# Moving one more field pair's products with the kept pairs to row units: new row schedule, one fewer reduction round, and dense-feature placement in the last bank

A Trainium2 kernel in raw Bass, reviewed for correctness before it was run.

## The reference

~~~python
import numpy as np
import jax
import jax.numpy as jnp
def _softmax(x, axis=-1):
    return jax.nn.softmax(x, axis=axis)
def _gelu(x):
    return jax.nn.gelu(x, approximate=True)
def _silu(x):
    return jax.nn.silu(x)
def _sigmoid(x):
    return jax.nn.sigmoid(x)
def _layernorm(x, axis=-1, eps=1e-05):
    m = jnp.mean(x, axis=axis, keepdims=True)
    v = jnp.var(x, axis=axis, keepdims=True)
    return (x - m) / jnp.sqrt(v + eps)
def _scatter_add(tgt, idx, src, axis=0):
    return tgt.at[idx].add(src)
def _segment_sum(src, seg, n):
    return jax.ops.segment_sum(src, seg, n)
kernel_name = 'mk_dlrm_tower_d1_rec_r8_516cde'
def setup_inputs(seed: int=0):
    np.random.seed(seed)
    _w = jnp.asarray
    def _rec_inputs():
        import jax
        import jax.numpy as jnp
        _tk = jax.random.key(seed)
        dense_ctx = jax.random.normal(jax.random.fold_in(_tk, 190), (512, 16), jnp.float32)
        ids = jnp.stack([jax.random.randint(jax.random.fold_in(_tk, 200 + f), (512,), 0, v, jnp.int32) for f, v in enumerate([1000, 1000, 1250, 1000, 1000, 125000, 12500, 1000, 12500, 125000, 125000, 12500, 1000, 1000, 1250, 1250, 12500, 1000, 12500, 12500, 1250, 1000, 1000, 1000, 12500, 1250, 1000, 1250, 1000, 1000, 1000, 1000, 1000, 1000, 1250, 1250, 1000, 1000, 12500, 1000])], axis=1)
        tbl_0 = 0.05 * jax.random.normal(jax.random.fold_in(_tk, 500 + 0), (1000, 64), jnp.float32)
        tbl_1 = 0.05 * jax.random.normal(jax.random.fold_in(_tk, 500 + 1), (1000, 64), jnp.float32)
        tbl_2 = 0.05 * jax.random.normal(jax.random.fold_in(_tk, 500 + 2), (1250, 64), jnp.float32)
        tbl_3 = 0.05 * jax.random.normal(jax.random.fold_in(_tk, 500 + 3), (1000, 64), jnp.float32)
        tbl_4 = 0.05 * jax.random.normal(jax.random.fold_in(_tk, 500 + 4), (1000, 64), jnp.float32)
        tbl_5 = 0.05 * jax.random.normal(jax.random.fold_in(_tk, 500 + 5), (125000, 64), jnp.float32)
        tbl_6 = 0.05 * jax.random.normal(jax.random.fold_in(_tk, 500 + 6), (12500, 64), jnp.float32)
        tbl_7 = 0.05 * jax.random.normal(jax.random.fold_in(_tk, 500 + 7), (1000, 64), jnp.float32)
        tbl_8 = 0.05 * jax.random.normal(jax.random.fold_in(_tk, 500 + 8), (12500, 64), jnp.float32)
        tbl_9 = 0.05 * jax.random.normal(jax.random.fold_in(_tk, 500 + 9), (125000, 64), jnp.float32)
        tbl_10 = 0.05 * jax.random.normal(jax.random.fold_in(_tk, 500 + 10), (125000, 64), jnp.float32)
        tbl_11 = 0.05 * jax.random.normal(jax.random.fold_in(_tk, 500 + 11), (12500, 64), jnp.float32)
        tbl_12 = 0.05 * jax.random.normal(jax.random.fold_in(_tk, 500 + 12), (1000, 64), jnp.float32)
        tbl_13 = 0.05 * jax.random.normal(jax.random.fold_in(_tk, 500 + 13), (1000, 64), jnp.float32)
        tbl_14 = 0.05 * jax.random.normal(jax.random.fold_in(_tk, 500 + 14), (1250, 64), jnp.float32)
        tbl_15 = 0.05 * jax.random.normal(jax.random.fold_in(_tk, 500 + 15), (1250, 64), jnp.float32)
        tbl_16 = 0.05 * jax.random.normal(jax.random.fold_in(_tk, 500 + 16), (12500, 64), jnp.float32)
        tbl_17 = 0.05 * jax.random.normal(jax.random.fold_in(_tk, 500 + 17), (1000, 64), jnp.float32)
        tbl_18 = 0.05 * jax.random.normal(jax.random.fold_in(_tk, 500 + 18), (12500, 64), jnp.float32)
        tbl_19 = 0.05 * jax.random.normal(jax.random.fold_in(_tk, 500 + 19), (12500, 64), jnp.float32)
        tbl_20 = 0.05 * jax.random.normal(jax.random.fold_in(_tk, 500 + 20), (1250, 64), jnp.float32)
        tbl_21 = 0.05 * jax.random.normal(jax.random.fold_in(_tk, 500 + 21), (1000, 64), jnp.float32)
        tbl_22 = 0.05 * jax.random.normal(jax.random.fold_in(_tk, 500 + 22), (1000, 64), jnp.float32)
        tbl_23 = 0.05 * jax.random.normal(jax.random.fold_in(_tk, 500 + 23), (1000, 64), jnp.float32)
        tbl_24 = 0.05 * jax.random.normal(jax.random.fold_in(_tk, 500 + 24), (12500, 64), jnp.float32)
        tbl_25 = 0.05 * jax.random.normal(jax.random.fold_in(_tk, 500 + 25), (1250, 64), jnp.float32)
        tbl_26 = 0.05 * jax.random.normal(jax.random.fold_in(_tk, 500 + 26), (1000, 64), jnp.float32)
        tbl_27 = 0.05 * jax.random.normal(jax.random.fold_in(_tk, 500 + 27), (1250, 64), jnp.float32)
        tbl_28 = 0.05 * jax.random.normal(jax.random.fold_in(_tk, 500 + 28), (1000, 64), jnp.float32)
        tbl_29 = 0.05 * jax.random.normal(jax.random.fold_in(_tk, 500 + 29), (1000, 64), jnp.float32)
        tbl_30 = 0.05 * jax.random.normal(jax.random.fold_in(_tk, 500 + 30), (1000, 64), jnp.float32)
        tbl_31 = 0.05 * jax.random.normal(jax.random.fold_in(_tk, 500 + 31), (1000, 64), jnp.float32)
        tbl_32 = 0.05 * jax.random.normal(jax.random.fold_in(_tk, 500 + 32), (1000, 64), jnp.float32)
        tbl_33 = 0.05 * jax.random.normal(jax.random.fold_in(_tk, 500 + 33), (1000, 64), jnp.float32)
        tbl_34 = 0.05 * jax.random.normal(jax.random.fold_in(_tk, 500 + 34), (1250, 64), jnp.float32)
        tbl_35 = 0.05 * jax.random.normal(jax.random.fold_in(_tk, 500 + 35), (1250, 64), jnp.float32)
        tbl_36 = 0.05 * jax.random.normal(jax.random.fold_in(_tk, 500 + 36), (1000, 64), jnp.float32)
        tbl_37 = 0.05 * jax.random.normal(jax.random.fold_in(_tk, 500 + 37), (1000, 64), jnp.float32)
        tbl_38 = 0.05 * jax.random.normal(jax.random.fold_in(_tk, 500 + 38), (12500, 64), jnp.float32)
        tbl_39 = 0.05 * jax.random.normal(jax.random.fold_in(_tk, 500 + 39), (1000, 64), jnp.float32)
        _rk = jax.random.fold_in(_tk, 7)
        W_top1 = 0.0354441 * jax.random.normal(jax.random.fold_in(_tk, 801), (796, 512), jnp.float32)
        W_top2 = 0.0441942 * jax.random.normal(jax.random.fold_in(_tk, 802), (512, 256), jnp.float32)
        W_top3 = 0.0625 * jax.random.normal(jax.random.fold_in(_tk, 803), (256, 1), jnp.float32)
        b_top1 = jnp.zeros((512,), jnp.float32)
        b_top2 = jnp.zeros((256,), jnp.float32)
        return (dense_ctx, ids, tbl_0, tbl_1, tbl_2, tbl_3, tbl_4, tbl_5, tbl_6, tbl_7, tbl_8, tbl_9, tbl_10, tbl_11, tbl_12, tbl_13, tbl_14, tbl_15, tbl_16, tbl_17, tbl_18, tbl_19, tbl_20, tbl_21, tbl_22, tbl_23, tbl_24, tbl_25, tbl_26, tbl_27, tbl_28, tbl_29, tbl_30, tbl_31, tbl_32, tbl_33, tbl_34, tbl_35, tbl_36, tbl_37, tbl_38, tbl_39, W_top1, b_top1, W_top2, b_top2, W_top3)
    dense_ctx, ids, tbl_0, tbl_1, tbl_2, tbl_3, tbl_4, tbl_5, tbl_6, tbl_7, tbl_8, tbl_9, tbl_10, tbl_11, tbl_12, tbl_13, tbl_14, tbl_15, tbl_16, tbl_17, tbl_18, tbl_19, tbl_20, tbl_21, tbl_22, tbl_23, tbl_24, tbl_25, tbl_26, tbl_27, tbl_28, tbl_29, tbl_30, tbl_31, tbl_32, tbl_33, tbl_34, tbl_35, tbl_36, tbl_37, tbl_38, tbl_39, W_top1, b_top1, W_top2, b_top2, W_top3 = _rec_inputs()
    def _L0_rec_setup():
        import jax, jax.numpy as jnp
        import numpy as np
        def _pair_indices(num_fields):
            i_idx, j_idx = np.triu_indices(num_fields, k=1)
            return (jnp.asarray(i_idx), jnp.asarray(j_idx))
        key = jax.random.key(seed)
        k1, k2 = jax.random.split(key)
        B, F, D = (256, 40, 64)
        P = F * (F - 1) // 2
        x = jax.random.normal(k1, (B, F, D), dtype=jnp.float32)
        W = jax.random.normal(k2, (P, D, D), dtype=jnp.float32) * (1.0 / np.sqrt(D))
        return {'x': x, 'W': W}
    _L0_rec_all = _L0_rec_setup()
    _L0_rec_in = {k: v for k, v in _L0_rec_all.items() if k in ('W',)}
    del _L0_rec_all
    return {'dense_ctx': dense_ctx, 'ids': ids, 'tbl_0': tbl_0, 'tbl_1': tbl_1, 'tbl_2': tbl_2, 'tbl_3': tbl_3, 'tbl_4': tbl_4, 'tbl_5': tbl_5, 'tbl_6': tbl_6, 'tbl_7': tbl_7, 'tbl_8': tbl_8, 'tbl_9': tbl_9, 'tbl_10': tbl_10, 'tbl_11': tbl_11, 'tbl_12': tbl_12, 'tbl_13': tbl_13, 'tbl_14': tbl_14, 'tbl_15': tbl_15, 'tbl_16': tbl_16, 'tbl_17': tbl_17, 'tbl_18': tbl_18, 'tbl_19': tbl_19, 'tbl_20': tbl_20, 'tbl_21': tbl_21, 'tbl_22': tbl_22, 'tbl_23': tbl_23, 'tbl_24': tbl_24, 'tbl_25': tbl_25, 'tbl_26': tbl_26, 'tbl_27': tbl_27, 'tbl_28': tbl_28, 'tbl_29': tbl_29, 'tbl_30': tbl_30, 'tbl_31': tbl_31, 'tbl_32': tbl_32, 'tbl_33': tbl_33, 'tbl_34': tbl_34, 'tbl_35': tbl_35, 'tbl_36': tbl_36, 'tbl_37': tbl_37, 'tbl_38': tbl_38, 'tbl_39': tbl_39, 'W_top1': W_top1, 'b_top1': b_top1, 'W_top2': W_top2, 'b_top2': b_top2, 'W_top3': W_top3, 'L0_rec_W': _L0_rec_in['W']}
def reference(dense_ctx, ids, tbl_0, tbl_1, tbl_2, tbl_3, tbl_4, tbl_5, tbl_6, tbl_7, tbl_8, tbl_9, tbl_10, tbl_11, tbl_12, tbl_13, tbl_14, tbl_15, tbl_16, tbl_17, tbl_18, tbl_19, tbl_20, tbl_21, tbl_22, tbl_23, tbl_24, tbl_25, tbl_26, tbl_27, tbl_28, tbl_29, tbl_30, tbl_31, tbl_32, tbl_33, tbl_34, tbl_35, tbl_36, tbl_37, tbl_38, tbl_39, W_top1, b_top1, W_top2, b_top2, W_top3, L0_rec_W):
    import jax
    import jax.numpy as jnp
    def _L0_rec_ref(x, W):
        import jax, jax.numpy as jnp
        import numpy as np
        def _pair_indices(num_fields):
            i_idx, j_idx = np.triu_indices(num_fields, k=1)
            return (jnp.asarray(i_idx), jnp.asarray(j_idx))
        B, F, D = x.shape
        i_idx, j_idx = _pair_indices(F)
        vi = x[:, i_idx, :]
        vj = x[:, j_idx, :]
        viW = jnp.einsum('bpd,pde->bpe', vi, W)
        out = jnp.einsum('bpe,bpe->bp', viW, vj)
        return out
    e = jnp.stack([tbl_0[ids[:, 0]], tbl_1[ids[:, 1]], tbl_2[ids[:, 2]], tbl_3[ids[:, 3]], tbl_4[ids[:, 4]], tbl_5[ids[:, 5]], tbl_6[ids[:, 6]], tbl_7[ids[:, 7]], tbl_8[ids[:, 8]], tbl_9[ids[:, 9]], tbl_10[ids[:, 10]], tbl_11[ids[:, 11]], tbl_12[ids[:, 12]], tbl_13[ids[:, 13]], tbl_14[ids[:, 14]], tbl_15[ids[:, 15]], tbl_16[ids[:, 16]], tbl_17[ids[:, 17]], tbl_18[ids[:, 18]], tbl_19[ids[:, 19]], tbl_20[ids[:, 20]], tbl_21[ids[:, 21]], tbl_22[ids[:, 22]], tbl_23[ids[:, 23]], tbl_24[ids[:, 24]], tbl_25[ids[:, 25]], tbl_26[ids[:, 26]], tbl_27[ids[:, 27]], tbl_28[ids[:, 28]], tbl_29[ids[:, 29]], tbl_30[ids[:, 30]], tbl_31[ids[:, 31]], tbl_32[ids[:, 32]], tbl_33[ids[:, 33]], tbl_34[ids[:, 34]], tbl_35[ids[:, 35]], tbl_36[ids[:, 36]], tbl_37[ids[:, 37]], tbl_38[ids[:, 38]], tbl_39[ids[:, 39]]], axis=1)
    z = _L0_rec_ref(e, L0_rec_W)
    z = z.reshape(z.shape[0], -1)
    h = jnp.concatenate([z, dense_ctx], axis=1)
    h = jnp.maximum(h @ W_top1 + b_top1, 0.0)
    h = jnp.maximum(h @ W_top2 + b_top2, 0.0)
    y = h @ W_top3
    return y
_drawn_inputs = setup_inputs
def setup_inputs(seed=0):
    import zlib
    import numpy as np
    out = dict(_drawn_inputs(seed))
    spreads = {'b_top1': (0.0, 0.1), 'b_top2': (0.0, 0.1)}
    factors = {}
    for name, (base, spread) in spreads.items():
        noise = np.random.default_rng([zlib.crc32(name.encode()), seed]).standard_normal(out[name].shape)
        drawn = base * np.exp(spread * noise) if base else spread * noise
        out[name] = jnp.asarray(drawn.astype(out[name].dtype))
    for name, factor in factors.items():
        out[name] = (out[name] * factor).astype(out[name].dtype)
    return out
~~~

## The kernel before

This version passed the check below.

~~~python
from contextlib import ExitStack
import numpy as np
import concourse.bass as bass
from concourse import mybir
ALU = mybir.AluOpType
ACT = mybir.ActivationFunctionType
F32 = mybir.dt.float32
I32 = mybir.dt.int32
P = 128
B = 512
BT = B // P
F = 40
D = 64
NP = F // 2
N_DENSE = 16
N1, N2 = 512, 256
M1, M2 = N1 // P, N2 // P
ONE_HOT_PAIRS = (0, 2, 4, 6)
ONE_HOT_FIELDS = (0, 1, 3, 4, 7, 12, 13, 17)
TABLE_ROWS = 1000
TK = 8
KEPT = ((1, 3, 5, 7), (8, 9, 10, 11))
KEPT_PAIRS = KEPT[0] + KEPT[1]
ROWS_FROM = (9, 16)
ROW_PROD_SLOTS = (4, 2)
ROW_W_SLOTS = 2
ROW_SUMS = 16
ROW_EVERY = (2.5, 1.8)
CHUNK = 8
W_SLOTS = 4
Y_SLOTS = 3
G_UNITS = 8
ROW_SLOTS = 4
ROUND = 4
ROW_LAG = 2
BANK_ROUNDS = 8
SUM_LAG = 3
MIX_SLOTS = 2
LEAD = 5
EARLY_JOBS = {0: [("look", 0), ("look", 2), ("turn", 1)], 3: [("look", 4), ("turn", 3)], 11: [("turn", 5)],
              16: [("look", 6)]}
EARLY_PAIRS = 7
TK_STEP = 2
TK_STEPS = TK // TK_STEP
ROWS_AT = {0: [(n, i) for n in range(2) for i in range(TK_STEPS)] + [(2, 0), (2, 1)], 1: [(2, 2)], 2: [(2, 3)],
           4: [(3, 0)], 7: [(3, 1)], 10: [(3, 2)], 13: [(3, 3)]}
PARTIAL_PAIRS = 2
PARTIAL_EVERY = 4
SPACER = 128
PACED_FROM = 12
def plan_order():
    one_hot, others = list(ONE_HOT_FIELDS), [f for f in range(F) if f not in ONE_HOT_FIELDS]
    return [(one_hot if p // 2 in ONE_HOT_PAIRS else others).pop(0) for p in range(F)]
ORDER = plan_order()
GATHERED = [k for k in range(NP) if k not in ONE_HOT_PAIRS]
def plan_units():
    units = []
    for k in range(1, NP):
        own = [("cross", m, k) for m in range(k) if not any(k >= ROWS_FROM[q] and m in KEPT[q] for q in range(2))]
        if k % 4 == 3:
            own.insert(min(k, 6), ("inner", k // 4))
        units += own
    start = units.index(("cross", 0, ROWS_FROM[0]))
    before_pool = units.index(("cross", 0, ROWS_FROM[1])) - start
    behind = [[] for _ in units]
    for i in range(BT * (NP - ROWS_FROM[0])):
        k, bt = ROWS_FROM[0] + i // BT, i % BT
        at = ROW_EVERY[0] * i
        if at > before_pool:
            at = before_pool + ROW_EVERY[1] * (i - before_pool / ROW_EVERY[0])
        behind[max(start + int(at), units.index(("cross", 0, k)) + 2 * bt)].append(("rows", k, bt, 0))
    for k in range(ROWS_FROM[1], NP):
        for bt in range(BT):
            behind[units.index(("cross", 0, k)) + 2 * bt + 1].append(("rows", k, bt, 1))
    units = [u for unit, more in zip(units, behind) for u in [unit] + more]
    return units, {k: units.index(("cross", 0, k)) for k in range(1, NP)}
UNITS, FIRST = plan_units()
STEPS = len(UNITS)
SUMMED = [s for s, u in enumerate(UNITS) if u[0] != "rows"]
ROWED, ROWED_POOL = ([s for s, u in enumerate(UNITS) if u[0] == "rows" and u[3] == q] for q in range(2))
NUMBER = {s: n for units in (SUMMED, ROWED, ROWED_POOL) for n, s in enumerate(units)}
CHUNKS = -(-len(SUMMED) // CHUNK)
ROUNDS = -(-len(SUMMED) // ROUND)
EARLY_BANKS = 2 * PARTIAL_PAIRS
ROW_BANKS = (EARLY_BANKS - 1, EARLY_BANKS + 1)
BANKS = EARLY_BANKS + 3
ROW_GROUPS = NP - ROWS_FROM[0]
GROUPS_IN_BANK = P // ROW_SUMS
LAST_UNITS = len(SUMMED) - ROUND * (ROUNDS - 1)
DENSE_ROW = 16
Z_TURN_AT = ROWED[BT * GROUPS_IN_BANK - 1] + 8
assert STEPS == 195 and ROUNDS == EARLY_BANKS * BANK_ROUNDS + 2 and LAST_UNITS == ROUND - 1
ROW_COLUMNS = ROW_SUMS * (NP - ROWS_FROM[0] + NP - ROWS_FROM[1])
assert P < ROW_COLUMNS <= 2 * P
INNER_AT = {u[1]: s for s, u in enumerate(UNITS) if u[0] == "inner"}
def pairs_of(s):
    unit = UNITS[s]
    if unit[0] == "cross":
        _, m, k = unit
        return [(h, h, hh, 2 * m + h, 2 * k + hh) for h in range(2) for hh in range(2)]
    a = 4 * unit[1]
    return [(n % 2, n // 2, n % 2 ^ n // 2, 2 * (a + n) + n % 2, 2 * (a + n) + 1 - n % 2) for n in range(4)]
def w_columns(s, bank, half):
    at = bank if UNITS[s][0] == "inner" else half
    return slice(D * at, D * at + D)
def bank_of_round(r):
    return (0, 1, 2, EARLY_BANKS, BANKS - 1)[r // BANK_ROUNDS]
def z_row(s, bank, half):
    r, u = divmod(NUMBER[s], ROUND)
    return bank_of_round(r), 32 * u + 4 * (r % BANK_ROUNDS) + 2 * bank + half
def row_pairs(k, q):
    return [(h, 2 * n + hh, 2 * k + h, 2 * m + hh) for h in range(2) for n, m in enumerate(KEPT[q]) for hh in range(2)]
def row_sum(k, q, h, n):
    return ROW_SUMS * (k - ROWS_FROM[q] + ROW_GROUPS * q) + ROW_SUMS // 2 * h + n
ROW_UNITS = [(k, q) for q in range(2) for k in range(ROWS_FROM[q], NP)]
def plan_jobs():
    jobs_at = [[] for _ in range(STEPS + 1)]
    for at, jobs in EARLY_JOBS.items():
        jobs_at[at] += jobs
    for k in range(EARLY_PAIRS, NP):
        jobs_at[FIRST[k] - LEAD].append(("turn", k))
    for q, s in INNER_AT.items():
        jobs_at[max(FIRST[4 * q + 3], s - 6)].append(("mix", q))
    for pair in range(PARTIAL_PAIRS):
        at = SUMMED[ROUND * BANK_ROUNDS * (2 + pair) - 1] + SUM_LAG + 3
        if pair == 1:
            at = max(at, Z_TURN_AT + 4)
        for m in range(M1):
            while any(job[0] == "turn" for jobs in jobs_at[at - PARTIAL_EVERY + 1:at + PARTIAL_EVERY] for job in jobs):
                at += 1
            jobs_at[at].append(("partial", pair, m))
            at += PARTIAL_EVERY
    jobs_at[Z_TURN_AT].append(("z_turn", 0))
    jobs_at[STEPS].append(("z_turn", 1))
    return jobs_at
JOBS_AT = plan_jobs()
JOBS = [job for at in JOBS_AT for job in at]
TURNS = [job for job in JOBS if job[0] != "mix"]
TURN_SEQ = {job: n for n, job in enumerate(TURNS)}
EARLY_TURNS = sum(job[0] != "mix" for job in JOBS_AT[0])
TURN_BANK = [2 * Y_SLOTS - n if n < EARLY_TURNS else 2 * Y_SLOTS for n in range(len(TURNS))]
ON_DVE = [job[0] == "partial" and job[1] > 0 for job in TURNS]
LOOKS = [job[1] for job in TURNS if job[0] == "look"]
def plan_row_groups():
    groups = []
    for n, (k, q) in enumerate(ROW_UNITS):
        j, units = k - ROWS_FROM[q], (ROWED, ROWED_POOL)[q]
        free = FIRST[EARLY_PAIRS - 1 if q == 0 else ROWS_FROM[1] - 2]
        if j >= ROW_W_SLOTS:
            free = units[BT * (j - ROW_W_SLOTS + 1) - 1]
        c = max(c for c in range(CHUNKS) if c < W_SLOTS or SUMMED[CHUNK * (c - W_SLOTS + 1) - 1] <= free)
        groups.append((free, n, c))
    return [(n, c) for _, n, c in sorted(groups)]
ROW_GROUP_AT = plan_row_groups()
assert LOOKS == list(ONE_HOT_PAIRS)
def round_at(s):
    last = s - SUM_LAG
    if last >= 0 and UNITS[last][0] != "rows" and NUMBER[last] % ROUND == ROUND - 1:
        return NUMBER[last] // ROUND
    return None
def last_of_round(r):
    return SUMMED[min(ROUND * r + ROUND, len(SUMMED)) - 1]
def dlrm_tower(nc, ids, ids_one_hot, row_numbers, small_tables, tables, dense_t, w_units, w_rows, w1, b1, w2, b2, w3, out):
    ctx = ExitStack()
    with ctx:
        def sb(name, shape, dt=F32):
            return ctx.enter_context(nc.sbuf_tensor(name, shape, dt))
        def ps(name, shape):
            return ctx.enter_context(nc.psum_tensor(name, shape, F32))
        def sem(name):
            return ctx.enter_context(nc.semaphore(name))
        ids_sb = sb("ids_sb", [P, BT, F], I32)
        ident = sb("ident", [P, P])
        selector = sb("selector", [P, 62])
        rows = sb("rows", [P, ROW_SLOTS, BT, 2 * D])
        kept = sb("kept", [P, 2, BT, 4, 2 * D])
        x = sb("x", [P, NP, B])
        numbers = sb("numbers", [P, TK])
        w_sb = sb("w_sb", [P, W_SLOTS, CHUNK * P])
        prod = sb("prod", [P, 2 * G_UNITS, B])
        z_sb = sb("z_sb", [P, BANKS, B])
        w3_sb = sb("w3_sb", [P, M2])
        b1_sb = sb("b1_sb", [P, M1])
        b2_sb = sb("b2_sb", [P, M2])
        x_mix = sb("x_mix", [P, MIX_SLOTS, 2, B])
        spacer = sb("spacer", [P, SPACER])
        with nc.sbuf_tensor("one_hot", [P, 2, TK, B], F32) as one_hot, \
                nc.sbuf_tensor("table", [P, len(LOOKS), 2, TK, D], F32) as table:
            pass
        row_prod = [sb("row_prod", [P, ROW_PROD_SLOTS[0], 2, B]), sb("row_prod_pool", [P, ROW_PROD_SLOTS[1], 2, B])]
        w_rows_sb = sb("w_rows_sb", [P, 2, ROW_W_SLOTS, B])
        z_rows = sb("z_rows", [P, BT, ROW_COLUMNS])
        w1_sb = sb("w1_sb", [P, BANKS, N1])
        w2_sb = sb("w2_sb", [P, M1, N2])
        partial_sb = sb("partial_sb", [P, M1 - 1, B])
        partial = [partial_sb[:, m, :] for m in range(M1 - 1)] + [z_sb[:, 0, :]]
        ids_all = x[:, NP - 2 * len(LOOKS):NP, :].bitcast(I32)
        h1_sb = prod[:, 0:M1, :]
        h2_sb = prod[:, M1:M1 + M2, :]
        y_sb = prod[0:1, M1 + M2, :]
        y_ps = ps("y_ps", [P, Y_SLOTS, 2, B])
        z_ps = ps("z_ps", [P, B])
        t_ps = ps("t_ps", [P, B])[:]
        def turn_ps(n):
            bank = TURN_BANK[n]
            return t_ps if bank == 2 * Y_SLOTS else y_ps[:, bank // 2, bank % 2, :]
        h1_ps = [y_ps[:, m // 2, m % 2, :] for m in range(M1)]
        h2_ps = [y_ps[:, 2, m, :] for m in range(M2)]
        out_ps = t_ps[0:1, :]
        ids_loaded = sem("ids_loaded")
        gathered = [sem(f"gathered{s}") for s in range(len(KEPT_PAIRS) + ROW_SLOTS)]
        w_rows_loaded = [[sem(f"w_rows_loaded{q}_{s}") for s in range(ROW_W_SLOTS)] for q in range(2)]
        w_loaded = [sem(f"w_loaded{s}") for s in range(W_SLOTS)]
        table_loaded = [sem(f"table_loaded{n}") for n in range(len(LOOKS))]
        looked_loaded = [sem(f"looked_loaded{n}") for n in range(len(LOOKS))]
        numbers_loaded = sem("numbers_loaded")
        w1_loaded = sem("w1_loaded")
        mlp_loaded = sem("mlp_loaded")
        dense_loaded = sem("dense_loaded")
        ident_zeroed = sem("ident_zeroed")
        ident_ready = sem("ident_ready")
        spaced = sem("spaced")
        selector_zeroed = sem("selector_zeroed")
        selector_ready = sem("selector_ready")
        z_zeroed = sem("z_zeroed")
        one_hot_made = sem("one_hot_made")
        one_hot_used = sem("one_hot_used")
        turned = sem("turned")
        turn_on_act = sem("turn_on_act")
        turn_on_dve = sem("turn_on_dve")
        mixed = sem("mixed")
        y_ready = sem("y_ready")
        prod_ready = sem("prod_ready")
        round_summed = sem("round_summed")
        rows_summed = sem("rows_summed")
        rows_halved = sem("rows_halved")
        rows_by_pool = sem("rows_by_pool")
        z_saved = sem("z_saved")
        h1_summed = sem("h1_summed")
        h1_added = sem("h1_added")
        h1_ready = sem("h1_ready")
        h2_summed = sem("h2_summed")
        h2_ready = sem("h2_ready")
        out_summed = sem("out_summed")
        out_ready = sem("out_ready")
        out_stored = sem("out_stored")
        def rows_of(n):
            kept_pairs = len(KEPT_PAIRS)
            if n < kept_pairs:
                return n, 1
            return kept_pairs + (n - kept_pairs) % ROW_SLOTS, (n - kept_pairs) // ROW_SLOTS + 1
        def rows_ap(n, bt):
            place, _ = rows_of(n)
            if n < len(KEPT_PAIRS):
                return kept[:, place // 4, bt, place % 4, :]
            return rows[:, place - len(KEPT_PAIRS), bt, :]
        def wait_turn_done(eng, n):
            if ON_DVE[n]:
                eng.wait_ge(turn_on_dve, sum(ON_DVE[:n + 1]))
            else:
                eng.wait_ge(turn_on_act, n + 1 - sum(ON_DVE[:n + 1]))
        def wait_x(eng, k):
            wait_turn_done(eng, TURN_SEQ["look" if k in ONE_HOT_PAIRS else "turn", k])
        block = ctx.enter_context(nc.Block())
        @block.sync
        def _(sp):
            def load_weights(c):
                if c >= W_SLOTS:
                    sp.wait_ge(y_ready, SUMMED[CHUNK * (c - W_SLOTS + 1) - 1] + 1)
                sp.dma_start(w_sb[:, c % W_SLOTS, :], w_units[c]).then_inc(w_loaded[c % W_SLOTS], 16)
            def load_row_weights(n):
                k, q = ROW_UNITS[n]
                j, units = k - ROWS_FROM[q], (ROWED, ROWED_POOL)[q]
                if j >= ROW_W_SLOTS:
                    sp.wait_ge(y_ready, units[BT * (j - ROW_W_SLOTS + 1) - 1] + 1)
                else:
                    sp.wait_ge(turned, TURN_SEQ["look", LOOKS[-1]] + 1)
                sp.dma_start(w_rows_sb[:, q, j % ROW_W_SLOTS, :],
                             w_rows[n]).then_inc(w_rows_loaded[q][j % ROW_W_SLOTS], 16)
            def load_ids(n):
                for h in range(2):
                    sp.dma_start(ids_all[:, 2 * n + h, :], ids_one_hot[2 * n + h:2 * n + h + 1, :].to_broadcast([P, B])
                                 ).then_inc(looked_loaded[n], 16)
            def load_tables(n):
                for h in range(2):
                    sp.dma_start(table[:, n, h, :, :], small_tables[2 * n + h]).then_inc(table_loaded[n], 16)
            sp.dma_start(numbers[:], row_numbers).then_inc(numbers_loaded, 16)
            load_ids(0)
            sp.dma_start(ids_sb[:], ids.rearrange("(t p) f -> p t f", p=P)).then_inc(ids_loaded, 16)
            load_tables(0)
            load_ids(1)
            load_tables(1)
            load_weights(0)
            for n in range(2, len(LOOKS)):
                load_ids(n)
                load_tables(n)
            for c in range(1, CHUNKS):
                load_weights(c)
                for n, behind in ROW_GROUP_AT:
                    if behind == c:
                        load_row_weights(n)
                if c == 5:
                    sp.wait_ge(z_zeroed, 1)
                    sp.dma_start(z_sb[DENSE_ROW:DENSE_ROW + N_DENSE, BANKS - 1, :],
                                 dense_t).then_inc(dense_loaded, 16)
                if c == 9:
                    sp.dma_start(w1_sb[:], w1).then_inc(w1_loaded, 16)
                if c == 11:
                    sp.dma_start(w2_sb[:], w2).then_inc(mlp_loaded, 16)
                    sp.dma_start(w3_sb[:], w3).then_inc(mlp_loaded, 16)
                    sp.dma_start(b1_sb[:], b1).then_inc(mlp_loaded, 16)
                    sp.dma_start(b2_sb[:], b2).then_inc(mlp_loaded, 16)
            sp.wait_ge(out_ready, 1)
            sp.dma_start(out.rearrange("b o -> o b"), y_sb).then_inc(out_stored, 16)
            sp.wait_ge(out_stored, 16)
        @block.gpsimd
        def _(pool):
            pool.memset(ident[:], 0.0).then_inc(ident_zeroed, 1)
            pool.wait_ge(ident_zeroed, 1)
            pool.affine_select(out=ident[:], in_=ident[:], compare_op=ALU.not_equal, fill=1.0, base=0,
                               pattern=[[-1, P]], channel_multiplier=1).then_inc(ident_ready, 1)
            def sum_rows(s):
                _, k, bt, q = UNITS[s]
                n, first = NUMBER[s], row_sum(k, q, 0, 0)
                prods = row_prod[1][:, n % ROW_PROD_SLOTS[1]].rearrange("p h (n e) -> p (h n) e", e=D)
                pool.wait_ge(prod_ready, s + 1)
                for level in range(5):
                    half = D >> level + 1
                    pool.tensor_tensor(prods[:, :, 0:half], prods[:, :, 0:half], prods[:, :, half:2 * half],
                                       ALU.add).then_inc(rows_halved, 1)
                    pool.wait_ge(rows_halved, 5 * n + level + 1)
                pool.tensor_tensor(z_rows[:, bt, first:first + ROW_SUMS], prods[:, :, 0], prods[:, :, 1],
                                   ALU.add).then_inc(rows_by_pool, 1)
            pool.wait_ge(ids_loaded, 16)
            summed = 0
            for n, k in enumerate(GATHERED):
                place, use = rows_of(n)
                if use > 1:
                    pool.wait_ge(turned, TURN_SEQ["turn", GATHERED[n - ROW_SLOTS]] + 1)
                for i in range(2 * BT):
                    h, bt = divmod(i, BT)
                    f = ORDER[2 * k + h]
                    if (at := 2 * BT * n + i) > 0:
                        pool.memset(spacer[:], 0.0).then_inc(spaced, 1)
                        pool.wait_ge(spaced, at)
                    if k >= PACED_FROM:
                        pace = FIRST[k - 2] + i * (FIRST[k - 1] - FIRST[k - 2]) // (2 * BT)
                        while summed < len(ROWED_POOL) and ROWED_POOL[summed] + 3 <= pace:
                            sum_rows(ROWED_POOL[summed])
                            summed += 1
                        pool.wait_ge(y_ready, pace)
                    pool.indirect_dma_start(
                        rows_ap(n, bt)[:, h * D:(h + 1) * D], None, tables[f],
                        bass.IndirectOffsetOnAxis(ap=ids_sb[:, bt, f:f + 1], axis=0),
                    ).then_inc(gathered[place], 16)
            for s in ROWED_POOL[summed:]:
                sum_rows(s)
        @block.scalar
        def _(act):
            def copy_turn(job):
                n = TURN_SEQ[job]
                if job[0] == "partial" and job[1]:
                    return
                act.wait_ge(turned, n + 1)
                if job[0] in ("look", "turn"):
                    act.activation(x[:, job[1], :], turn_ps(n), ACT.Copy).then_inc(turn_on_act, 1)
                elif job[0] == "z_turn":
                    own = slice(0, ROW_COLUMNS - P if job[1] else P)
                    act.activation(z_sb[own, ROW_BANKS[job[1]], :], turn_ps(n)[own, :], ACT.Copy).then_inc(turn_on_act, 1)
                else:
                    act.activation(partial[job[2]], turn_ps(n), ACT.Copy).then_inc(turn_on_act, 1)
            def mix(q):
                if q >= MIX_SLOTS:
                    act.wait_ge(prod_ready, INNER_AT[q - MIX_SLOTS] + 1)
                for n in range(4):
                    k, into, other = 4 * q + n, D * (n % 2 ^ n // 2), D * (1 - n % 2)
                    wait_x(act, k)
                    act.activation(x_mix[into:into + D, q % MIX_SLOTS, n // 2, :], x[other:other + D, k, :],
                                   ACT.Copy).then_inc(mixed, 1)
            def save_bank(r):
                act.wait_ge(round_summed, r + 1)
                act.activation(z_sb[:, bank_of_round(r), :], z_ps[:], ACT.Copy).then_inc(z_saved, 1)
            def sum_rows(s):
                _, k, bt, q = UNITS[s]
                act.wait_ge(prod_ready, s + 1)
                for h in range(2):
                    for n in range(ROW_SUMS // 2):
                        own = row_prod[0][:, NUMBER[s] % ROW_PROD_SLOTS[0], h, D * n:D * n + D]
                        column = row_sum(k, q, h, n)
                        ins = act.activation(own, own, ACT.Copy, accum_out=z_rows[:, bt, column:column + 1])
                ins.then_inc(rows_summed, 1)
            for s in range(STEPS):
                for job in JOBS_AT[s]:
                    if job[0] == "mix":
                        mix(job[1])
                    else:
                        copy_turn(job)
                if (r := round_at(s)) is not None and r % BANK_ROUNDS == BANK_ROUNDS - 1:
                    save_bank(r)
                if s - ROW_LAG in ROWED:
                    sum_rows(s - ROW_LAG)
            save_bank(ROUNDS - 1)
            copy_turn(JOBS_AT[STEPS][0])
            act.wait_ge(mlp_loaded, 64)
            for m in range(M1):
                act.wait_ge(h1_added, m + 1)
                act.activation(h1_sb[:, m, :], partial[m], ACT.Relu, bias=b1_sb[:, m:m + 1]).then_inc(h1_ready, 1)
            for m in range(M2):
                act.wait_ge(h2_summed, m + 1)
                act.activation(h2_sb[:, m, :], h2_ps[m], ACT.Relu, bias=b2_sb[:, m:m + 1]).then_inc(h2_ready, 1)
            act.wait_ge(out_summed, 1)
            act.activation(y_sb, out_ps, ACT.Copy).then_inc(out_ready, 1)
        @block.vector
        def _(dve):
            dve.memset(selector[:], 0.0).then_inc(selector_zeroed, 1)
            dve.memset(z_sb[:, BANKS - 1, :], 0.0).then_inc(z_zeroed, 1)
            dve.wait_ge(selector_zeroed, 1)
            for n in range(2):
                dve.memset(selector[D * n:D * n + D, 30 + n:31 + n], 1.0).then_inc(selector_ready, 1)
            def make_rows(n, step):
                if n == 0 and step == 0:
                    dve.wait_ge(numbers_loaded, 16)
                if step == 0:
                    dve.wait_ge(looked_loaded[n], 32)
                if n > 0 and step < TK_STEPS - 1:
                    dve.wait_ge(one_hot_used, (TK_STEPS - 1) * (n - 1) + step + 1)
                elif n > 0:
                    dve.wait_ge(turned, TURN_SEQ["look", LOOKS[n - 1]] + 1)
                for k in range(TK_STEP * step, TK_STEP * step + TK_STEP):
                    for h in range(2):
                        ins = dve.tensor_scalar(one_hot[:, h, k, :], ids_all[:, 2 * n + h, :],
                                                numbers[:, k:k + 1], None, ALU.is_equal)
                ins.then_inc(one_hot_made, 1)
            def add_partial(job):
                n = TURN_SEQ[job]
                dve.wait_ge(turned, n + 1)
                dve.tensor_tensor(partial[job[2]], turn_ps(n), partial[job[2]], ALU.add).then_inc(turn_on_dve, 1)
            def multiply(s):
                unit, n = UNITS[s], NUMBER[s]
                if unit[0] == "rows":
                    q = unit[3]
                    if n >= ROW_PROD_SLOTS[q]:
                        dve.wait_ge((rows_summed, rows_by_pool)[q], n - ROW_PROD_SLOTS[q] + 1)
                    if n == 0:
                        for place in range(4 * q, 4 * q + 4):
                            dve.wait_ge(gathered[place], 16 * 2 * BT)
                    leaf = kept[:, q, unit[2]:unit[2] + 1, :, :].rearrange("p o n d -> p o (n d)")
                    dve.wait_ge(y_ready, s + 1)
                    dve.tensor_tensor(row_prod[q][:, n % ROW_PROD_SLOTS[q]], y_ps[:, s % Y_SLOTS],
                                      leaf.to_broadcast([P, 2, B]), ALU.mult).then_inc(prod_ready, 1)
                    return
                if n >= G_UNITS:
                    dve.wait_ge(round_summed, (n - G_UNITS) // ROUND + 1)
                if unit[0] == "cross":
                    if unit[1] == 0:
                        wait_x(dve, unit[2])
                    leaf = x[:, unit[2]:unit[2] + 1, :].to_broadcast([P, 2, B])
                else:
                    dve.wait_ge(mixed, 4 * unit[1] + 4)
                    leaf = x_mix[:, unit[1] % MIX_SLOTS, :, :]
                at = 2 * (n % G_UNITS)
                dve.wait_ge(y_ready, s + 1)
                dve.tensor_tensor(prod[:, at:at + 2, :], y_ps[:, s % Y_SLOTS], leaf, ALU.mult).then_inc(prod_ready, 1)
            for s in range(STEPS):
                for n, step in ROWS_AT.get(s, ()):
                    make_rows(n, step)
                for job in JOBS_AT[s]:
                    if job[0] == "partial" and job[1]:
                        add_partial(job)
                multiply(s)
            for m in range(M1):
                dve.wait_ge(h1_summed, m + 1)
                dve.tensor_tensor(partial[m], h1_ps[m], partial[m], ALU.add).then_inc(h1_added, 1)
        @block.tensor
        def _(pe):
            def look_up(pair, dst):
                n = LOOKS.index(pair)
                pe.wait_ge(table_loaded[n], 32)
                for k in range(TK):
                    if k % TK_STEP == 0:
                        pe.wait_ge(one_hot_made, TK_STEPS * n + k // TK_STEP + 1)
                    for h in range(2):
                        ins = pe.matmul(dst[D * h:D * h + D, :], table[:, n, h, k, :], one_hot[:, h, k, :],
                                        start=(k == 0), stop=(k == TK - 1))
                    if k == TK - 1:
                        ins.then_inc(turned, 1)
                    elif k % TK_STEP == TK_STEP - 1:
                        ins.then_inc(one_hot_used, 1)
            def turn(job):
                n = TURN_SEQ[job]
                dst = turn_ps(n)
                if TURN_BANK[n] in TURN_BANK[:n]:
                    wait_turn_done(pe, max(i for i in range(n) if TURN_BANK[i] == TURN_BANK[n]))
                if job[0] == "look":
                    look_up(job[1], dst)
                elif job[0] == "turn":
                    at = GATHERED.index(job[1])
                    place, use = rows_of(at)
                    pe.wait_ge(gathered[place], 16 * 2 * BT * use)
                    for bt in range(BT):
                        ins = pe.transpose(dst[:, P * bt:P * bt + P], rows_ap(at, bt), ident[:])
                    ins.then_inc(turned, 1)
                elif job[0] == "z_turn":
                    own = slice(P * job[1], min(P * job[1] + P, ROW_COLUMNS))
                    pe.wait_ge(rows_summed, BT * (ROW_GROUPS if job[1] else GROUPS_IN_BANK))
                    if job[1]:
                        pe.wait_ge(rows_by_pool, len(ROWED_POOL))
                    for bt in range(BT):
                        ins = pe.transpose(dst[0:own.stop - own.start, P * bt:P * bt + P], z_rows[:, bt, own], ident[:])
                    ins.then_inc(turned, 1)
                else:
                    _, pair, m = job
                    if m == 0:
                        if pair == 0:
                            pe.wait_ge(w1_loaded, 16)
                        pe.wait_ge(z_saved, 2 + pair)
                        if pair == 1:
                            wait_turn_done(pe, TURN_SEQ["z_turn", 0])
                    for b in (2 * pair, 2 * pair + 1):
                        ins = pe.matmul(dst, w1_sb[:, b, P * m:P * m + P], z_sb[:, b, :],
                                        start=(b % 2 == 0), stop=(b % 2 == 1))
                    ins.then_inc(turned, 1)
            def multiply(s):
                unit, c = UNITS[s], NUMBER[s] // CHUNK
                if unit[0] == "rows":
                    if unit[2] == 0:
                        j, q = unit[1] - ROWS_FROM[unit[3]], unit[3]
                        pe.wait_ge(w_rows_loaded[q][j % ROW_W_SLOTS], 16 * (j // ROW_W_SLOTS + 1))
                elif NUMBER[s] % CHUNK == 0:
                    pe.wait_ge(w_loaded[c % W_SLOTS], 16 * (c // W_SLOTS + 1))
                if s >= Y_SLOTS:
                    pe.wait_ge(prod_ready, s - Y_SLOTS + 1)
                elif any(bank // 2 == s for bank in TURN_BANK[:EARLY_TURNS]):
                    wait_turn_done(pe, max(n for n in range(EARLY_TURNS) if TURN_BANK[n] // 2 == s))
                at, slot = P * (NUMBER[s] % CHUNK), s % Y_SLOTS
                low, high = slice(0, D), slice(D, P)
                if unit[0] == "rows":
                    _, k, bt, q = unit
                    for h, own in enumerate((low, high)):
                        ins = pe.matmul(y_ps[:, slot, h, :], x[own, k, P * bt:P * bt + P],
                                        w_rows_sb[own, q, (k - ROWS_FROM[q]) % ROW_W_SLOTS, :], start=True, stop=True)
                    ins.then_inc(y_ready, 1)
                    return
                if unit[0] == "cross":
                    _, m, k = unit
                    if m == 0:
                        wait_x(pe, k)
                    if k == 1:
                        wait_x(pe, 0)
                    for h, own in enumerate((low, high)):
                        ins = pe.matmul(y_ps[:, slot, h, :], w_sb[own, c % W_SLOTS, at:at + P], x[own, m, :],
                                        start=True, stop=True)
                    ins.then_inc(y_ready, 1)
                    return
                for bank in range(2):
                    for h, own in enumerate((low, high)):
                        ins = pe.matmul(y_ps[(low, high)[h ^ bank], slot, bank, :],
                                        w_sb[own, c % W_SLOTS, at + D * bank:at + D * bank + D],
                                        x[own, 4 * unit[1] + 2 * bank + h, :], start=True, stop=True)
                ins.then_inc(y_ready, 1)
            def sum_round(r):
                units = range(ROUND * r, min(ROUND * r + ROUND, len(SUMMED)))
                pe.wait_ge(prod_ready, last_of_round(r) + 1)
                if r == 0:
                    pe.wait_ge(selector_ready, 2)
                elif r % BANK_ROUNDS == 0:
                    pe.wait_ge(z_saved, r // BANK_ROUNDS)
                row = 4 * (r % BANK_ROUNDS)
                for n in range(2):
                    for u in units:
                        last = n == 1 and (r % BANK_ROUNDS == BANK_ROUNDS - 1 or r == ROUNDS - 1)
                        q = 32 * (u % ROUND)
                        ins = pe.matmul(z_ps[q:q + 32, :], selector[:, 30 - row - 2 * n:62 - row - 2 * n],
                                        prod[:, 2 * (u % G_UNITS) + n, :],
                                        start=(n == 0 and row == 0), stop=last)
                if r == ROUNDS - 1:
                    pe.wait_ge(dense_loaded, 16)
                    ins = pe.matmul(z_ps[32 * LAST_UNITS:32 * LAST_UNITS + 32, :], ident[:, 0:32], z_sb[:, BANKS - 1, :],
                                    start=False, stop=True)
                ins.then_inc(round_summed, 1)
            def first_layer(b, m):
                if m == 0 and b == ROW_BANKS[1]:
                    wait_turn_done(pe, TURN_SEQ["z_turn", 1])
                elif m == 0:
                    pe.wait_ge(z_saved, 4 if b == EARLY_BANKS else 5)
                own = slice(0, ROW_COLUMNS - P if b == ROW_BANKS[1] else P)
                return pe.matmul(h1_ps[m], w1_sb[own, b, P * m:P * m + P], z_sb[own, b, :],
                                 start=(b == EARLY_BANKS), stop=(b == ROW_BANKS[1]))
            pe.wait_ge(ident_ready, 1)
            for s in range(STEPS):
                for job in JOBS_AT[s]:
                    if job[0] != "mix":
                        turn(job)
                multiply(s)
                if (r := round_at(s)) is not None:
                    sum_round(r)
            for r in range(ROUNDS - 1):
                if last_of_round(r) + SUM_LAG >= STEPS:
                    sum_round(r)
            assert STEPS % Y_SLOTS == 0
            pe.wait_ge(prod_ready, STEPS - 2)
            for m in range(2):
                first_layer(EARLY_BANKS, m)
            sum_round(ROUNDS - 1)
            pe.wait_ge(prod_ready, STEPS)
            for m in range(2, M1):
                first_layer(EARLY_BANKS, m)
            turn(JOBS_AT[STEPS][0])
            for b in (BANKS - 1, ROW_BANKS[1]):
                for m in range(M1):
                    ins = first_layer(b, m)
                    if b == ROW_BANKS[1]:
                        ins.then_inc(h1_summed, 1)
            pe.wait_ge(mlp_loaded, 64)
            for k in range(M1):
                pe.wait_ge(h1_ready, k + 1)
                for m in range(M2):
                    ins = pe.matmul(h2_ps[m], w2_sb[:, k, P * m:P * m + P], h1_sb[:, k, :],
                                    start=(k == 0), stop=(k == M1 - 1))
                    if k == M1 - 1:
                        ins.then_inc(h2_summed, 1)
            for k in range(M2):
                pe.wait_ge(h2_ready, k + 1)
                ins = pe.matmul(out_ps, w3_sb[:, k:k + 1], h2_sb[:, k, :], start=(k == 0), stop=(k == M2 - 1))
            ins.then_inc(out_summed, 1)
def pair_numbers():
    return {p: n for n, p in enumerate(zip(*np.triu_indices(F, k=1)))}
def lay_out_units(w):
    number = pair_numbers()
    laid = np.zeros((CHUNKS, P, CHUNK, P), w.dtype)
    for s in SUMMED:
        c, at = divmod(NUMBER[s], CHUNK)
        for rows, bank, half, i, j in pairs_of(s):
            i, j = ORDER[i], ORDER[j]
            m = w[number[(i, j)]] if i < j else w[number[(j, i)]].T
            laid[c, D * rows:D * rows + D, at, w_columns(s, bank, half)] = m
    return laid.reshape(CHUNKS, P, CHUNK * P)
def lay_out_rows(w):
    number = pair_numbers()
    laid = np.zeros((len(ROW_UNITS), P, B), w.dtype)
    for at, (k, q) in enumerate(ROW_UNITS):
        for h, n, i, j in row_pairs(k, q):
            i, j = ORDER[i], ORDER[j]
            laid[at, D * h:D * h + D, D * n:D * n + D] = w[number[(i, j)]] if i < j else w[number[(j, i)]].T
    return laid
def lay_out_top1(w):
    number = pair_numbers()
    laid = np.zeros((P, BANKS, N1), w.dtype)
    for s in SUMMED:
        for _, bank, half, i, j in pairs_of(s):
            z_bank, row = z_row(s, bank, half)
            i, j = ORDER[i], ORDER[j]
            laid[row, z_bank] = w[number[(min(i, j), max(i, j))]]
    for k, q in ROW_UNITS:
        for h, n, i, j in row_pairs(k, q):
            z_bank, row = divmod(row_sum(k, q, h, n), P)
            i, j = ORDER[i], ORDER[j]
            laid[row, ROW_BANKS[z_bank]] = w[number[(min(i, j), max(i, j))]]
    dense_row = 32 * LAST_UNITS + DENSE_ROW
    laid[dense_row:dense_row + N_DENSE, BANKS - 1] = w[len(number):]
    return laid
def lay_out_table(t):
    laid = np.zeros((P * TK, D), t.dtype)
    laid[:TABLE_ROWS] = t
    return laid.reshape(P, TK, D)
def kernel(**inputs):
    import concourse.bacc as _bacc
    from concourse.bass_utils import run_bass_kernel_spmd as _run
    a = {name: np.ascontiguousarray(x) for name, x in inputs.items()}
    gathered = [f for f in range(F) if f not in ONE_HOT_FIELDS]
    arrays = {
        "in_ids": a["ids"],
        "in_ids_one_hot": np.ascontiguousarray(a["ids"][:, ONE_HOT_FIELDS].T),
        "in_row_numbers": np.arange(P * TK, dtype=np.float32).reshape(P, TK),
        "in_small_tables": np.stack([lay_out_table(a[f"tbl_{f}"]) for f in ONE_HOT_FIELDS]),
        **{f"in_tbl_{f}": a[f"tbl_{f}"] for f in gathered},
        "in_dense_t": np.ascontiguousarray(a["dense_ctx"].T),
        "in_w_units": lay_out_units(a["L0_rec_W"]),
        "in_w_rows": lay_out_rows(a["L0_rec_W"]),
        "in_w1": lay_out_top1(a["W_top1"]),
        "in_b1": np.ascontiguousarray(a["b_top1"].reshape(M1, P).T),
        "in_w2": np.ascontiguousarray(a["W_top2"].reshape(M1, P, N2).transpose(1, 0, 2)),
        "in_b2": np.ascontiguousarray(a["b_top2"].reshape(M2, P).T),
        "in_w3": np.ascontiguousarray(a["W_top3"].reshape(M2, P).T),
    }
    nc = _bacc.Bacc("TRN2", target_bir_lowering=False, num_devices=1)
    ap = {name: nc.dram_tensor(name, x.shape, mybir.dt.from_np(x.dtype), kind="ExternalInput").ap()
          for name, x in arrays.items()}
    out = nc.dram_tensor("out_y", (B, 1), F32, kind="ExternalOutput").ap()
    dlrm_tower(nc, ap["in_ids"], ap["in_ids_one_hot"], ap["in_row_numbers"], ap["in_small_tables"],
               {f: ap[f"in_tbl_{f}"] for f in gathered}, ap["in_dense_t"], ap["in_w_units"], ap["in_w_rows"],
               ap["in_w1"], ap["in_b1"], ap["in_w2"], ap["in_b2"], ap["in_w3"], out)
    r = _run(nc, [arrays], core_ids=[0])
    return r.results[0]["out_y"]
~~~

## The change

The change lets pair 8 also take its products with kept pairs 1, 3, 5 and 7 through row units, so `ROWS_FROM[0]` drops from 9 to 8. Four cross units become four row units; the 195 steps stay, and summed units fall from 135 to 131, which saves one selector-matmul round. `ROW_EVERY` is retuned to spread the 48 ScalarE row units over the remaining schedule. The last round is now the first of its bank, so the dense-feature matmul opens its own PSUM quadrant with `start=True`.

~~~diff
--- before.py
+++ after.py
@@ -20,13 +20,13 @@
 TABLE_ROWS = 1000
 TK = 8
 KEPT = ((1, 3, 5, 7), (8, 9, 10, 11))
 KEPT_PAIRS = KEPT[0] + KEPT[1]
-ROWS_FROM = (9, 16)
+ROWS_FROM = (8, 16)
 ROW_PROD_SLOTS = (4, 2)
 ROW_W_SLOTS = 2
 ROW_SUMS = 16
-ROW_EVERY = (2.5, 1.8)
+ROW_EVERY = (2.3, 1.85)
 CHUNK = 8
 W_SLOTS = 4
 Y_SLOTS = 3
 G_UNITS = 8
@@ -88,9 +88,9 @@
 GROUPS_IN_BANK = P // ROW_SUMS
 LAST_UNITS = len(SUMMED) - ROUND * (ROUNDS - 1)
 DENSE_ROW = 16
 Z_TURN_AT = ROWED[BT * GROUPS_IN_BANK - 1] + 8
-assert STEPS == 195 and ROUNDS == EARLY_BANKS * BANK_ROUNDS + 2 and LAST_UNITS == ROUND - 1
+assert STEPS == 195 and ROUNDS == EARLY_BANKS * BANK_ROUNDS + 1 and LAST_UNITS == ROUND - 1
 ROW_COLUMNS = ROW_SUMS * (NP - ROWS_FROM[0] + NP - ROWS_FROM[1])
 assert P < ROW_COLUMNS <= 2 * P
 INNER_AT = {u[1]: s for s, u in enumerate(UNITS) if u[0] == "inner"}
 def pairs_of(s):
@@ -575,9 +575,9 @@
                                         start=(n == 0 and row == 0), stop=last)
                 if r == ROUNDS - 1:
                     pe.wait_ge(dense_loaded, 16)
                     ins = pe.matmul(z_ps[32 * LAST_UNITS:32 * LAST_UNITS + 32, :], ident[:, 0:32], z_sb[:, BANKS - 1, :],
-                                    start=False, stop=True)
+                                    start=True, stop=True)
                 ins.then_inc(round_summed, 1)
             def first_layer(b, m):
                 if m == 0 and b == ROW_BANKS[1]:
                     wait_turn_done(pe, TURN_SEQ["z_turn", 1])
~~~

## The check

The check is the build for the chip, then a run in the instruction-level simulator with its race detector on. The run must end, and the outputs must be finite and agree with the reference within bounds. The ways it can end:

A. it passes
B. a data race: two accesses to the same memory (SBUF, PSUM or DRAM) that nothing orders, a PSUM bank conflict among them
C. a semaphore race: a wait that different increments can meet, or an increment or clear that is not ordered with a wait and can change what the wait sees
D. deadlock or hang: instructions wait on each other for ever, whether the build finds the cycle, the simulator stops, or the run times out
E. NaN or inf turns up in an output or on the way
F. wrong values: finite, but they differ from the reference by more than the check allows
G. a read of memory that was never written or still holds another tile's data, or an access out of bounds
H. the build refuses the kernel: no space, an operand or instruction that the hardware rules do not allow, or a check of the builder such as low-precision accumulation
I. the chip stops the program with an error

## The review, before the run

**Counts.** Summed units per k are 1, 2, 4, 4, 5, 6, 8, 4, 5, 6, 8, 8, 9, 10, 12, 8, 9, 10, 12, which total 131. Row units number 48 + 16, so STEPS is 195. ROUNDS is 33 and LAST_UNITS is 3, so the assert holds. ROW_COLUMNS is 256, within 2 * P.

**Last round and z_ps.** Round 32 has row 0, so its n == 0 matmuls start quadrants 0 to 2. Nothing in this bank's turn has written quadrant 3, so `start=True` on the dense matmul is required and correct. PSUM written-bits are cleared per bank and quadrant (Trainium skill, "PSUM — Partial Sum Buffer"), so the other quadrants keep their sums. Dense data lands at row 112, matching `dense_row`. The round waits for `z_saved` >= 4. Bank 4 is saved at step SUMMED[127] + 3 = 192, inside ScalarE's loop.

**SBUF.** `z_rows` grows by 256 bytes per partition. The total is about 200.6 KB, below the roughly 208 KiB usable. The reused one_hot/table region is still written only after the last look-up: `w_rows_sb` waits on `turned`, the others follow through later `y_ready`/`prod_ready` values.

**Row weights and gathers.** Groups are issued by non-decreasing `free`, and each slot waits for the last row unit of group j - 2. Every gather pace for k >= 12 stays below FIRST[k-1], well before turn k. The GpSimd row units sit at steps 123 to 188, and its tail loop finishes all 16.

**x and kept.** Every row unit follows `("cross", 0, k)`, so x[k] is ready. The four kept places are waited for at n == 0.

**Jobs.** The first z_turn falls at ROWED[31] + 8 = 142. ScalarE sums ROWED[31] = 134 at its step 136, so that wait is met. The second partial pair starts at 153, after both its inputs.

**End of the ScalarE row schedule, the least trusted place.** The start index is 30 and `before_pool` is 92 - 30 = 62. For the final row unit, i = 47:

- at = 62 + 1.85 * (47 - 62 / 2.3) = 99.08.
- The unit goes behind index 30 + 99 = 129, while summed indices run to 130.
- Only one unit follows it, so `ROWED[-1]` is step 193 of 0..194.

ScalarE sums row units only in `for s in range(STEPS)`, under `if s - ROW_LAG in ROWED: sum_rows(s - ROW_LAG)`. With ROW_LAG = 2 the largest step it reaches is 192. Step 193 would need s = 195, which the loop never visits. After the loop come `save_bank(ROUNDS - 1)` and `copy_turn(JOBS_AT[STEPS][0])`, and no leftover `sum_rows`.

In the old version the same arithmetic gives 38 + int(58 + 1.8 * (43 - 23.2)) = 131 of 0..134. The last ScalarE row unit was then at step 191 and was summed at 193. The missing tail did no harm there.

`rows_summed` therefore stops at 47. The second z_turn on TensorE executes `pe.wait_ge(rows_summed, BT * (ROW_GROUPS if job[1] else GROUPS_IN_BANK))`, which is 4 * 12 = 48. No other instruction increments that semaphore.

TensorE stops there. ScalarE waits for `turned` in `copy_turn`, VectorE waits for `h1_summed`, and SP waits for `out_ready`. VectorE's own slot waits need at most 47 - 4 + 1 = 44, so the main loop completes and the stall comes in the tail.

The wait also keeps TensorE from reading the eight-plus-eight unwritten `z_rows` columns of k = 19, bt = 3. An uninitialised read or a wrong value therefore cannot come first. The unit at step 193 writes a `row_prod` slot that nobody reads, and its slot wait is met, so there is no race.

Chances: A 3%, B 1%, C 1%, D 92%, E 0.5%, F 1%, G 1%, H 0.4%, I 0.1%.

Forecast: D.

## The result

The version deadlocked.

~~~text
DeadlockException: Deadlock detected!
simulate(): machine quiescent with 10 timeline(s) still parked — deadlock:
  core 0 I-140: parked on SemWait { wait: SyncWait { sync_type: semaphore, id: 158, ant_name: Some("out_ready"), wait_mode: sem_ge_imm, wait_value: Some(1), wait_reg: None }, receive_overhead_ns: 0 }
  core 0 I-1953: parked on SemWait { wait: SyncWait { sync_type: semaphore, id: 141, ant_name: Some("turned"), wait_mode: sem_ge_imm, wait_value: Some(30), wait_reg: None }, receive_overhead_ns: 8 }
  core 0 I-1955: parked on DeviceAcquire { device: Engine { engine: Activation, component: WAIT_STAGE }, role: OTHER, parts: DeviceParts { mask: 65535, mode: 0 } }
  core 0 I-2669: parked on SemWait { wait: SyncWait { sync_type: semaphore, id: 152, ant_name: Some("h1_summed"), wait_mode: sem_ge_imm, wait_value: Some(1), wait_reg: None }, receive_overhead_ns: 7 }
  core 0 I-2671: parked on DeviceAcquire { device: Engine { engine: DVE, component: WAIT_STAGE }, role: OTHER, parts: DeviceParts { mask: 65535, mode: 0 } }
  core 0 I-2673: parked on DeviceAcquire { device: Engine { engine: DVE, component: WAIT_STAGE }, role: OTHER, parts: DeviceParts { mask: 65535, mode: 0 } }
  core 0 I-2675: parked on DeviceAcquire { device: Engine { engine: DVE, component: WAIT_STAGE }, role: OTHER, parts: DeviceParts { mask: 65535, mode: 0 } }
  core 0 I-3851: parked on SemWait { wait: SyncWait { sync_type: semaphore, id: 148, ant_name: Some("rows_summed"), wait_mode: sem_ge_imm, wait_value: Some(48), wait_reg: None }, receive_overhead_ns: 12 }
  core 0 I-3886: parked on DeviceAcquire { device: Engine { engine: DVE, component: WAIT_STAGE }, role: OTHER, parts: DeviceParts { mask: 65535, mode: 0 } }
  core 0 I-3897: parked on SemWait { wait: SyncWait { sync_type: semaphore, id: 96, ant_name: Some("barrier_Pool_Activation_PE_DVE_SP_gather"), wait_mode: sem_ge_imm, wait_value: Some(4), wait_reg: None }, receive_overhead_ns: 8 }
  Core 0: PE is stuck at I-3851 (EventSemaphore, just before kernel.py:509): rows_summed (Sem148) is 47 and must be >= 48. Everything found on this core that adds to it has run; ACT I-1949 (Activation, kernel.py:390) is the last in program order.
  Core 0: PL is stuck at I-3897 (EventSemaphore, just after kernel.py:332): barrier_Pool_Activation_PE_DVE_SP_gather (Sem96) is 0 and must be >= 4. ACT I-3888 (Drain, just after kernel.py:412) would add 1, but comes 10 instructions after I-1953, where ACT is stuck; 3 more instructions would add to it.
[cut]
~~~

## The repair

A later version passed the same check. Against the failing version:

~~~diff
--- before.py
+++ after.py
@@ -25,7 +25,7 @@
 ROW_PROD_SLOTS = (4, 2)
 ROW_W_SLOTS = 2
 ROW_SUMS = 16
-ROW_EVERY = (2.3, 1.85)
+ROW_EVERY = (2.25, 1.8)
 CHUNK = 8
 W_SLOTS = 4
 Y_SLOTS = 3
~~~

## Why

The fault is an increment that no engine's program contains. It is not a cycle of waits.

ScalarE sums its row units only inside its main loop:

- `for s in range(STEPS):`
- `if s - ROW_LAG in ROWED:` followed by `sum_rows(s - ROW_LAG)`

With `STEPS` = 195 and `ROW_LAG = 2`, the largest step this reaches is 192. After the loop come `save_bank(ROUNDS - 1)` and `copy_turn(JOBS_AT[STEPS][0])`, with no sweep for row units that remain. GpSimd has such a sweep, `for s in ROWED_POOL[summed:]:`, and TensorE has one for late rounds.

`plan_units` sets the step of the last ScalarE row unit. With `ROWS_FROM = (8, 16)` there are 131 summed units, `start` is 30 and `before_pool` is 62. For i = 47, with `ROW_EVERY = (2.3, 1.85)`, `at` = 62 + 1.85 * (47 - 62 / 2.3) = 99.08, so the unit goes behind summed unit 129. Units 0 to 129 and all 64 row units are then placed, so this last one is step 130 + 64 - 1 = 193. The unit for i = 46 is at step 190 and is still reached.

ScalarE therefore increments `rows_summed` 47 times. On TensorE, after the main loop, the remaining rounds and the first matmuls of the first layer, `turn(JOBS_AT[STEPS][0])` executes `pe.wait_ge(rows_summed, BT * (ROW_GROUPS if job[1] else GROUPS_IN_BANK))`. Its value is 4 * 12 = 48. The tool says the same: "rows_summed (Sem148) is 47 and must be >= 48. Everything found on this core that adds to it has run".

The other waits follow from that stop:

- ScalarE has left its loop and waits in `copy_turn` for `turned` >= 30. There are 4 looks, 16 turns, 8 partials and 2 z_turns, so the thirtieth is this z_turn.
- VectorE waits for `h1_summed`, and SP for `out_ready`.
- GpSimd is parked at a barrier whose count is 0.

In the version before, the same arithmetic gave 38 + int(58 + 1.8 * 19.8) = 131 of 0..134. The last unit was step 191, summed at 193. The missing sweep was already there and cost nothing.

The repair changes only `ROW_EVERY`, to `(2.25, 1.8)`. For i = 47, `at` becomes 62 + 1.8 * (47 - 62 / 2.25) = 97 in exact arithmetic, and rounding below that would give 96. The last unit is then behind unit 127 or 126, at step 191 or 189, and is summed at 193 or 191. All 48 increments occur, and the wait is met with its data written.

That is a cure for this schedule, and it silences nothing. It does not add the missing sweep, so another spacing could bring the fault back. By the same arithmetic either constant alone would do: `(2.3, 1.8)` ends at step 192 and `(2.25, 1.85)` at step 191 (both not run). A sweep over each s in `ROWED` with s + `ROW_LAG` >= `STEPS`, placed after the loop and before `copy_turn(JOBS_AT[STEPS][0])`, would supply the missing increments whatever the spacing, and an assert on `ROWED[-1]` would refuse a spacing that needs them (neither run).

Keeping the old spacing was not open either. `(2.5, 1.8)` with the new `ROWS_FROM` gives index 30 + 101 = 131 in a list whose last index is 130 (not run).

The round-count assert and `start=True` on the dense matmul have no part in the deadlock, and both stand unchanged in the version that passed.

## On a chip

It would hang on a chip as well: TensorE's wait for 48 can never be met, because the kernel's code holds only 47 increments of `rows_summed`. The skill page "Debugging Trainium Hangs" names unsatisfiable semaphore waits as a cause of kernel hangs. No run on a chip is shown.

## The review in hindsight

The forecast was right, for the cause the tool reports. The deciding step was to compute the last placement instead of trusting the count of units: "`ROWED[-1]` is step 193 of 0..194". The review then set that number against the largest step ScalarE reaches: "With ROW_LAG = 2 the largest step it reaches is 192."

It also ran the same arithmetic on the version before and found step 191. That explained why an old gap in the loop showed only now, and kept the earlier pass from counting as evidence.

It predicted 47 against 48. It also named where ScalarE, VectorE and SP would park, and all three match the tool. It ruled out an uninitialised read coming first by noting that the same wait keeps TensorE from the unwritten `z_rows` columns.

The printed material shows no real flaw in the review.

## What to carry to other kernels

When a consumer runs a fixed lag behind a loop, check that the last item plus the lag is still inside the loop, or that a sweep follows it, ahead of any wait on that engine that needs the swept items. Do this again whenever a spacing constant or a unit count moves the schedule, because an earlier version may have passed with a step or two to spare. Compare the engines: if two of them drain their leftovers after the loop and a third does not, work out that third engine's last item with real numbers. Then compare the total of increments with the largest wait on that semaphore.
